# A change to a kernel

A Trainium2 kernel in raw Bass. Each change is traced through the code before it is run; then its result is given, and at the end why.

## The kernel

This version passes the check below. Parts that the changes do not touch are left out, as marked.

~~~python
from contextlib import ExitStack
import numpy as np
import concourse.bass as bass
from concourse import mybir
P = 128
D = 256
KH = D // P
WIDE = D + 16
PAIR = 2 * P
RING = 32
HALF = RING // 2
AHEAD = HALF // 2
TWO = 2
# ... lines 14 to 17 left out
BW = 2
SUPER = 18
COLS = 2 * SUPER
THIRDS = 3
SPAN = COLS // THIRDS
PARTS = 6
HEADS = 4
WIDTH = COLS // PARTS
BATCH = 8
TILE_ONES = BATCH + TWO
ALONE = 2 * TWO + BATCH
# ... lines 29 to 45 left out
def gnn(nc, x, src, dst, edge_weight, w1, b1, w2, b2, gamma, beta, eps_gin, w3, lists, stage_dram, z_dram, x1_dram, out):
    f32, i32, bf16 = mybir.dt.float32, mybir.dt.int32, mybir.dt.bfloat16
# ... lines 48 to 50 left out
    ds = bass.ds
    N, E = x.shape[0], src.shape[0]
    NT = -(-N // P)
    LAST = N - (NT - 1) * P
    NP, ROUNDS, PADP, NB = edge_sizes(E)
    ROWS = NB * P
    NBK, SPARE, ENTRIES = list_sizes(N, E)
    NB1 = NBK + 1
# ... lines 59 to 62 left out
    BUCKET = BW * P
    assert NT == NBK * BW and NS * SUPER <= ROWS and NBK + COLS * P // SLOTS <= P and 2 * NS + 4 == NT and (-(-CHUNKS // (2 * RING)) + 1) * RING <= ROWS + RING
    assert RING == 32 and BATCH == 8 and NT % 2 == 0 and GROUP * XBUFS <= RING
# ... lines 66 to 68 left out
    WORK = COLS * NBK // 2 + COLS * NBK // 4 + 2 * PARTS * WIDTH * P
    ZEROS = ENTRIES // (P * P)
    LG = NT - (NG - 1) * GROUP
    assert BUCKET * GROUP * P == 1 << 17 and EARLY % 2 == 0 and EARLY < NG - 3
    assert NG % 2 == 1 and NG > XBUFS and LG == 2 and (N - (NG - 1) * GROUP * P) % LG == 0
    ctx = ExitStack()
    with ctx:
        def sb(name, shape, dt):
            return ctx.enter_context(nc.sbuf_tensor(name, shape, dt))
        def sem(name):
            return ctx.enter_context(nc.semaphore(name))
        x_pair = sb("x_pair", [P, 2, 2, D], f32)
        z_pair = sb("z_pair", [P, 2, KH, 2 * P], f32)
        ring_rows = sb("ring", [P, RING, 2, WIDE], f32)
        ring = ring_rows[:, :, :, 0:D]
        summands = ring_rows[:, :, :, 0:D + 1]
        ring_self = ring_rows[:, :, :, D]
        srcT = sb("srcT", [P, ROWS + RING, 2], i32)
        dstT = sb("dstT", [P, ROWS, 2], f32)
        wT = sb("wT", [P, ROWS, 2], f32)
        selfT = sb("selfT", [P, ROWS, 2], f32)
# ... lines 90 to 102 left out
        bucket_i = sb("bucket_i", [P, COLS], i32)
        local_i = sb("local_i", [P, COLS], i32)
        pad = sb("pad", [P, COLS], f32)
        bucket_f = sb("bucket_f", [P, COLS], f32)
        row_total = sb("row_total", [P, THIRDS, NB1], bf16)
        within = sb("within", [P, COLS], f32)
        key = sb("key", [P, COLS], f32)
        runs_i = sb("runs_i", [P, NB1], i32)
        runs_to = sb("runs_to", [P, NB1], f32)
        run_at = sb("run_at", [P, NB1], f32)
        first_slot = sb("first_slot", [P, NB1], f32)
        many = sb("many", [P, NB1], f32)
        place_f = sb("place_f", [P, COLS], f32)
        place_i = sb("place_i", [P, COLS], i32)
        parts_i = sb("parts_i", [P, 2, COLS], i32)
# ... lines 118 to 120 left out
        ranks_f = sb("ranks_f", [P, THIRDS + 1, NB1], f32)
        slot_is = sb("slot_is", [P, 2, WIDTH, SLOTS], f32)
        filled = sb("filled", [P, NB1], f32)
        shifted = sb("shifted", [P, NB1 + 1], f32)
        jump = sb("jump", [P, NB1], f32)
        chosen = sb("chosen", [P, NB1], f32)
        taken = sb("taken", [P, NB1], f32)
        target_f = sb("target_f", [P, NS], f32)
        run_bucket = sb("run_bucket", [P, NS], f32)
        run_begin = sb("run_begin", [P, NS], f32)
        begin_row = sb("begin_row", [P, NB1], f32)
        region_i = sb("region_i", [P, NB1], i32)
        run_offset = sb("run_offset", [P, 1], f32)
        target = sb("target", [P, NS], i32)
        packed = sb("packed", [P, 2, 2 * SLOTS], f32)
        chunk_at = sb("chunk_at", [P, BLOCKS], f32)
# ... lines 137 to 149 stand in the diff
        idx = sb("idx", [P, RING, 2], i32)
        ident = sb("ident", [P, P], f32)
        self_term = sb("self_term", [P, P], f32)
        iota_f = sb("iota_f", [P, BUCKET], f32)
        part_i = sb("part_i", [P, 1], i32)
        part_f = sb("part_f", [P, 1], f32)
        iota_i = work[:, 0:BUCKET].bitcast(i32)
        limit_i = work[:, BUCKET:BUCKET + NT + 1].bitcast(i32)
        col_i = work[:, 2000:2000 + SPAN * SPAN].bitcast(i32).rearrange("p (a b) -> p a b", a=SPAN)
        limit = work[:, 3400:3400 + NT + 1]
        sweep_i = work[0:1, 3600:3600 + NT + 1].bitcast(i32)
        sweep_f = work[0:1, 3800:3800 + NT + 1]
        below = work[:, 512:512 + NB * 2 * NT].rearrange("p (b a t) -> p b a t", a=2, t=NT)
        ones = sb("ones", [P, 1], f32)
        zeros = sb("zeros", [1, 2 * D], bf16)
        unsorted_p = sb("unsorted_p", [P, 1], f32)
        row = work[0:1, 4000:4000 + 12 * (NT + 1)].rearrange("p (a t) -> p a t", a=12)
        row_i = work[0:1, 5200:5200 + 3 * NT].bitcast(i32).rearrange("p (a t) -> p a t", a=3)
        flag = sb("flag", [1, 3], f32)
        table = sb("table", [1, NT, 10], mybir.dt.uint16)
        sweeps = sb("sweeps", [1, 1], i32)
        w1s = sb("w1s", [P, KH, D], f32)
        w2s = sb("w2s", [P, KH, D], f32)
        w3s = work[:, 8704:8704 + KH * D].rearrange("p (k n) -> p k n", k=KH)
        cols = sb("cols", [P, 4, KH], f32)
# ... lines 175 to 177 left out
        agg = sb("agg", [P, 2, D], f32)
        aggT = sb("aggT", [P, KH, 2 * P], f32)
        hidT = sb("hidT", [P, KH, 2 * P], f32)
        zstats = sb("zstats", [P, KH, DUOS, 6], f32)
        zmv = sb("zmv", [P, KH, 2], f32)
        zsd = sb("zsd", [P, KH], f32)
        zrstd = sb("zrstd", [P, KH], f32)
        scale = sb("scale", [P, KH], f32)
        shift = sb("shift", [P, KH], f32)
        ring_flat = ring_rows[:, :, :, :].rearrange("p a c d -> p (a c d)")
        z_group = ring_flat[:, 0:XBUFS * GROUP * D].rearrange("p (g m f n) -> p g m f n", g=XBUFS, m=GROUP // 2, f=KH)
        x_group = ring_flat[:, XBUFS * GROUP * D:2 * XBUFS * GROUP * D].rearrange("p (g t d) -> p g t d", g=XBUFS, t=GROUP)
        zn = ones_flat[:, 0:2 * GROUP * D].rearrange("p (b f n) -> p b f n", b=2, f=KH)
# ... lines 191 to 195 left out
        ps = ctx.enter_context(nc.psum_tensor("ps", [P, 8, 512], f32))
        acc = [ps[:, b, 0:D] for b in range(2)]
        acc_wide = [ps[:, b, 0:D + 1] for b in range(2)]
# ... lines 199 to 202 left out
        p_rank = ps[:, 0, D + 1:D + 1 + (THIRDS + 1) * NB1].rearrange("p (q j) -> p q j", j=NB1)
# ... lines 204 to 210 left out
        bucket_nodes = flat[:, 0:BUCKET]
        p_base = flat[:, rest:rest + THIRDS * NB1].rearrange("p (q j) -> p q j", j=NB1)
        rest += THIRDS * NB1
        p_packed = flat[:, rest:rest + 2 * COLS].rearrange("p (f c) -> p f c", f=2)
        assert rest + 2 * COLS <= 1024
        p_counts = ps[0:1, 5, 0:2 * NT]
        p_unsorted = ps[:, 6, 0:1]
        member = work[:, 0:COLS * NBK // 2].bitcast(bf16).rearrange("p (c j) -> p c j", j=NBK)
        half_sum = work[:, COLS * NBK // 2:COLS * NBK // 2 + COLS * NBK // 4].bitcast(bf16).rearrange("p (q c j) -> p q c j", q=THIRDS, j=NBK)
        at_of_run = COLS * NBK // 2 + COLS * NBK // 4
        at_values = at_of_run + PARTS * WIDTH * P
        of_run = work[:, at_of_run:at_values].rearrange("p (b c n) -> p b c n", b=PARTS, n=P)
        values = work[:, at_values:at_values + PARTS * WIDTH * P].rearrange("p (b c n f) -> p b c n f", b=PARTS, n=SLOTS, f=2)
        assert at_values + PARTS * WIDTH * P == WORK and NS * 2 * SLOTS <= WORK
        all_runs = work[:, 0:NS * 2 * SLOTS].rearrange("p (s n) -> p s n", s=NS)
        rows2 = work[:, 0:BLOCKS * 2 * P].rearrange("p (b n f) -> p b n f", n=P, f=2)
        ring_f = ring_rows[:, :, :, :].rearrange("p a c d -> p (a c d)")
        assert BLOCKS * 2 * P <= NS * 2 * SLOTS and NS * 2 * SLOTS + 4 * P <= 8704 and RING * 2 <= 4 * P and LG <= 2
        EARLY_CHUNKS = 2 * RING
        p_keys = ps[:, 0, D:D + P]
        p_most = ps[0:1, 0, D + P:D + 2 * P]
        most = sb("most", [P, 1], f32)
        most_i = sb("most_i", [1, STEPS], i32)
        normed_by = sb("normed_by", [1, STEPS], mybir.dt.uint16)
        key_i = work[:, NS * 2 * SLOTS:NS * 2 * SLOTS + 4 * P].bitcast(i32)
        idx2 = srcT[:, :, :].rearrange("p r c -> p (r c)")
        into2 = dstT[:, :, :].rearrange("p r c -> p (r c)")
        w2T = wT[:, :, :].rearrange("p r c -> p (r c)")
        acc2 = [ps[:, b, :] for b in range(2)]
# ... lines 240 to 250 stand in the diff
        sumT = work[:, BW * D:2 * BW * D].rearrange("p (t k n) -> p t k n", t=BW, k=KH)
        one_list = NB * PAIR
        as_list = lambda of, at: of[:, at:at + one_list].rearrange("p (b e) -> p b e", b=NB)
        src_i = as_list(ring_f, HALF * 2 * WIDE).bitcast(i32)
        src_f = as_list(ring_f, HALF * 2 * WIDE + one_list)
        dst_i = as_list(ones_flat, 0).bitcast(i32)
        next_i = as_list(ones_flat, one_list).bitcast(i32)
        down_f = as_list(ones_flat, 2 * one_list)
        dst_f = as_list(work, NS * 2 * SLOTS)
        w_f = as_list(work, NS * 2 * SLOTS + one_list)
        assert NS * 2 * SLOTS + 2 * one_list <= WORK
# ... lines 262 to 274 left out
        s_setup = sem("s_setup")
# ... lines 276 to 331 left out
        s_chunks = sem("s_chunks")
# ... lines 333 to 345 left out
        s_landed2 = sem("s_landed2")
        s_onehot2 = sem("s_onehot2")
        s_added2 = sem("s_added2")
# ... lines 349 to 360 left out
        s_vn = sem("s_vn")
        s_y = sem("s_y")
        s_out = sem("s_out")
        s_passed = {e.engine: sem(f"s_passed_{n}") for n, e in (("dve", nc.vector), ("sp", nc.sync), ("pool", nc.gpsimd), ("act", nc.scalar), ("pe", nc.tensor))}
        block = ctx.enter_context(nc.Block())
        def entry(eng, j, columns):
            _, values = nc.values_load_multi_w_load_instructions(
# ... lines 368 to 376 stand in the diff
        FIRST_SLOT = XBUFS - (NG - XBUFS) % XBUFS
        def slot_of(g):
            return (g + FIRST_SLOT) & (XBUFS - 1)
        def x_tile(g, t):
            return x_group[:, ds(slot_of(g), 1), t, :].rearrange("p a d -> p (a d)")
# ... lines 382 to 388 stand in the diff
        def _(sp):
            def edges(to, of, count, at, s):
                rows, rest = divmod(count, PAIR)
                full = rows // P
                n = 0
                if full:
                    sp.dma_start(to[:, 0:full, :], of[at:at + full * P * PAIR].rearrange("(b p e) -> p b e", p=P, e=PAIR)).then_inc(s, 16)
                    n += 1
                if rows % P:
                    sp.dma_start(to[0:rows % P, full, :], of[at + full * P * PAIR:at + rows * PAIR].rearrange("(p e) -> p e", e=PAIR)).then_inc(s, 16)
                    n += 1
                if rest:
                    sp.dma_start(to[rows % P:rows % P + 1, rows // P, 0:rest], of[at + rows * PAIR:at + count].rearrange("(p e) -> p e", p=1)).then_inc(s, 16)
# ... lines 402 to 419 left out
            for t in range(0, NT, GROUP):
                n = min(GROUP, NT - t)
                sp.dma_start(x1_dram[t * P:(t + n) * P, :].rearrange("(t p) d -> p t d", p=P),
                             zero_row[:, :].unsqueeze(1).to_broadcast([P, n, D])).then_inc(s_x1_zero, 16)
            sp.wait_ge(s_table, 1)
            n_sweeps = sp.value_load(sweeps[0:1, 0:1], min_val=1, max_val=NT)
# ... lines 426 to 478 left out
            rounds2 = sp.value_load(rounds_i[0:1, 0:1], min_val=2, max_val=-(-CHUNKS // (2 * RING)))
            pairs2 = sp.value_load(rounds_i[0:1, 1:2], min_val=0, max_val=CHUNKS // 2)
            def load_idx2(row, h):
                sp.dma_start(idx[:, h * HALF:(h + 1) * HALF, :], srcT[:, ds(row + h * HALF, HALF), :]).then_inc(s_idx2[h], 16)
            def landed2(r, g):
                with sp.If(r * RING + g * TWO < pairs2):
                    sp.wait_ge(s_row2[g], r * (32 * TWO) + 32 * TWO)
                    sp.sem_inc(s_landed2, TWO)
# ... lines 487 to 501 left out
        def _(pool):
# ... lines 503 to 506 left out
            nc.gpsimd.memset(srcT[:, ROWS:ROWS + RING, :], 0).then_inc(s_fill, 1)
            nc.gpsimd.iota(part_i[:, :], pattern=[[0, 1]], base=0, channel_multiplier=1).then_inc(s_iota, 1)
            nc.gpsimd.iota(iota_i, pattern=[[1, BUCKET]], base=0, channel_multiplier=0).then_inc(s_iota, 1)
# ... lines 510 to 564 left out
            pool.wait_ge(s_chunks, 1)
# ... lines 566 to 581 left out
            _, normed = nc.values_load_multi_w_load_instructions(
# ... lines 583 to 599 left out
            with pool.Fori(1, rounds2) as r:
                for h in range(2):
                    pool.wait_ge(s_idx2[h], r * 16)
                    stand(pool)
                    for q in range(h * HALF, (h + 1) * HALF, TWO):
                        with pool.If(r * RING + q < pairs2):
                            pool.wait_ge(s_added2, r * RING + q + 2)
# ... lines 607 to 609 left out
        def _(dve):
            done = [0]
            def setup(ins):
                done[0] += 1
                ins.then_inc(s_setup, 1)
            def sync():
                dve.wait_ge(s_setup, done[0])
# ... lines 617 to 636 left out
            nc.vector.memset(zeros[:, :], 0.0).then_inc(s_const, 1)
# ... lines 638 to 649 left out
            lo, end, slo, send, new, tmp, rep, off = (row[0:1, k, 0:NT] for k in range(8))
# ... lines 651 to 719 left out
            def members(k):
# ... lines 721 to 724 left out
                nc.vector.tensor_scalar(bucket_i[:, :], src_k, 8, None, ALU.arith_shift_right).then_inc(s_sort, 1)
                nc.vector.tensor_scalar(local_i[:, :], src_k, BUCKET - 1, None, ALU.bitwise_and).then_inc(s_sort, 1)
                nc.vector.tensor_scalar(pad[:, :], dst_k, float(BIG), None, ALU.is_ge).then_inc(s_sort, 1)
# ... lines 728 to 758 left out
            def places(k, fore):
# ... lines 760 to 768 left out
                nc.vector.tensor_scalar(runs_i[:, :], total, float(SLOTS - 1), None, ALU.add).then_inc(s_sort, 1)
                after(k, n0 + 2)
                nc.vector.tensor_scalar(runs_i[:, :], runs_i[:, :], 6, None, ALU.arith_shift_right).then_inc(s_sort, 1)
                after(k, n0 + 3)
                nc.vector.tensor_tensor_scan(runs_to[:, :], many[:, :], runs_i[:, :], 0.0, ALU.mult, ALU.add).then_inc(s_sort, 1)
                after(k, n0 + 4)
                nc.vector.tensor_tensor(run_at[:, :], runs_to[:, :], runs_i[:, :], ALU.subtract).then_inc(s_sort, 1)
                after(k, n0 + 5)
                if fore:
                    nc.vector.scalar_tensor_tensor(out=first_slot[:, :], in0=runs_to[:, :], scalar=float(SLOTS), in1=total,
                                                   op0=ALU.mult, op1=ALU.subtract).then_inc(s_sort, 1)
                else:
                    nc.vector.tensor_scalar(first_slot[:, :], run_at[:, :], float(SLOTS), None, ALU.mult).then_inc(s_sort, 1)
# ... lines 782 to 784 left out
                nc.vector.tensor_tensor(shifted[:, 1:NB1 + 1], filled[:, :], first_slot[:, :], ALU.subtract).then_inc(s_sort, 1)
                after(k, n0 + 8)
                of_third(0)
                nc.vector.tensor_tensor(jump[:, :], shifted[:, 1:NB1 + 1], shifted[:, 0:NB1], ALU.subtract).then_inc(s_sort, 1)
                nc.vector.tensor_tensor(filled[:, :], filled[:, :], total, ALU.add).then_inc(s_sort, 1)
# ... lines 790 to 794 left out
                nc.vector.scalar_tensor_tensor(out=taken[:, :], in0=run_at[:, :], scalar=part_f[:, 0:1], in1=many[:, :],
                                               op0=ALU.is_le, op1=ALU.mult,
                                               accum_out=run_bucket[:, ds(k, 1)]).then_inc(s_sort, 1)
                nc.vector.scalar_tensor_tensor(out=within[:, :], in0=pad[:, :], scalar=float(P * SLOTS), in1=within[:, :],
# ... lines 799 to 810 left out
                nc.vector.tensor_scalar(parts_i[:, 0, :], place_i[:, :], 6, None, ALU.arith_shift_right).then_inc(s_sort, 1)
                nc.vector.tensor_scalar(parts_i[:, 1, :], place_i[:, :], SLOTS - 1, None, ALU.bitwise_and).then_inc(s_sort, 1)
# ... lines 813 to 822 left out
            def keyed(k, parts, tile=None):
                found = None
                for q in parts:
                    mine = slice(q * WIDTH, (q + 1) * WIDTH)
# ... lines 827 to 840 left out
            MAKES = slice(SHARED, SWEEP + 1)
            def ones_of_tile(j, bank, found):
                shared, new, head, m4, m2, off, sweep = found
                counted = sweep * RING + off
                base = tile_base[:, j:j + 1] if isinstance(j, int) else tile_base[:, ds(j, 1)]
                def equal(to, at, n):
                    at = nc.s_assert_within(at, 0, ROWS - n, skip_runtime_bounds_check_because=IN_RANGE)
                    return nc.vector.scalar_tensor_tensor(
                        out=to.rearrange("p b c n -> p (b c) n"),
# ... lines 850 to 855 left out
                equal(shared_of[bank], shared, 1).then_inc(s_onehot, 1)
                with dve.If(new < m4):
                    with dve.Fori(new, m4, 2 * TWO) as p:
# ... lines 859 to 862 left out
                with dve.If(m4 < head):
                    dve.wait_ge(s_added, m4 + counted + (TILE_ONES - TWO))
                    stand(dve)
                    equal(loop_of[:, 0:TWO], m4, TWO).then_inc(s_onehot, TWO)
                equal(heads_of[bank], head, BATCH)
                equal(last_of[bank], m2, 1).then_inc(s_onehot, TILE_ONES - 1)
            def z_stats(m):
                dve.wait_ge(s_z, m + 1)
                stand(dve)
                for f in range(KH):
# ... lines 873 to 875 left out
            setup(nc.vector.tensor_tensor(selfT[:, :, :], srcT[:, 0:ROWS, :], dstT[:, :, :], ALU.subtract))
# ... lines 877 to 879 left out
            sync()
            nc.vector.tensor_copy(selfT[:, PADP:PADP + RING, :], selfT[:, 0:RING, :]).then_inc(s_selves, 1)
            dve.wait_ge(s_selves, 1)
            setup(nc.vector.tensor_copy(p_iota, iota_f[:, 0:P]))
            sync()
            FLAT_ROWS = SPAN * NBK // NB1
            many_at = flat[:, 0:FLAT_ROWS * NB1].rearrange("p (b j) -> p b j", j=NB1)
# ... lines 887 to 905 stand in the diff
                setup(nc.vector.memset(shifted[:, NB1:NB1 + 1], 0.0))
                sync()
                setup(nc.vector.tensor_tensor(jump[:, :], shifted[:, 1:NB1 + 1], shifted[:, 0:NB1], ALU.subtract))
                sync()
                for n0 in range(0, NS, FLAT_ROWS):
                    for n in range(n0, min(n0 + FLAT_ROWS, NS)):
                        setup(nc.vector.scalar_tensor_tensor(out=many_at[:, n - n0, :], in0=iota_f[:, 0:NB1], scalar=run_bucket[:, n:n + 1],
                                                             in1=jump[:, :], op0=ALU.is_lt, op1=ALU.mult,
                                                             accum_out=run_begin[:, n:n + 1]))
                    sync()
                nc.vector.scalar_tensor_tensor(out=target[:, :], in0=target_f[:, :], scalar=run_offset[:, 0:1], in1=run_begin[:, :],
# ... lines 917 to 937 stand in the diff
                setup(nc.vector.memset(table2[0:1, 0:1, PREV2], 0))
                setup(nc.vector.tensor_copy(table2[0:1, 1:NBK, PREV2], first_pair[0:1, 0:NBK - 1]))
                sync()
                setup(nc.vector.tensor_tensor(taken[0:1, 0:NBK], first_pair[0:1, 0:NBK], batches_i[:, 2, :], ALU.subtract))
                sync()
                setup(nc.vector.tensor_copy(table2[0:1, :, M42], taken[0:1, 0:NBK]))
                for b0 in range(0, BLOCKS, FLAT_ROWS):
                    for b in range(b0, min(b0 + FLAT_ROWS, BLOCKS)):
                        setup(nc.vector.scalar_tensor_tensor(out=many_at[:, b - b0, :], in0=first_chunk[:, :], scalar=chunk_at[:, b:b + 1],
                                                             in1=jump[:, :], op0=ALU.is_le, op1=ALU.mult, accum_out=chunk_row[:, b:b + 1]))
# ... lines 948 to 954 stand in the diff
            def block(k, old, fore):
                members(k)
                if old >= 1:
                    second = keyed(k - 1, range(PARTS // 2), 2 * k + 1)
                else:
                    second = entry(dve, 2 * k + 1, MAKES)
# ... lines 961 to 975 left out
            setup(nc.vector.memset(filled[:, NBK:NB1], float(SPARE + P * SLOTS)))
# ... lines 977 to 993 left out
            for m in range(KH):
                nc.vector.bn_stats(zstats[:, m, DUOS - 1, :], z_pair[:, (DUOS - 1) % 2, m, 0:P + LAST]).then_inc(s_zst, 1)
            dve.wait_ge(s_zst, KH * DUOS)
            for m in range(KH):
# ... lines 998 to 1001 left out
            dve.wait_ge(s_bn, KH)
# ... lines 1003 to 1006 left out
            nc.vector.tensor_tensor(shift[:, :], cols[:, 3, :], shift[:, :], ALU.subtract).then_inc(s_affine, 1)
# ... lines 1008 to 1015 left out
            def add_group(g, size, half):
                for t in range(size):
# ... lines 1018 to 1020 left out
                    nc.vector.scalar_tensor_tensor(
                        out=mine, in0=mine, scalar=2.0, in1=ps[:, half * GROUP + t, 0:D], op0=ALU.mult, op1=ALU.add).then_inc(s_u, 1)
# ... lines 1023 to 1046 left out
            def early_indices():
# ... lines 1048 to 1052 left out
                nc.vector.tensor_scalar(idx[:, :, :].rearrange("p q c -> p (q c)"), key_i[:, 0:EARLY_CHUNKS], 8, None,
                                        ALU.arith_shift_right).then_inc(s_early, 1)
                setup(nc.vector.tensor_scalar(most_i[:, :], most_i[:, :], 17, None, ALU.arith_shift_right))
# ... lines 1056 to 1081 left out
            for n in range(N_INDICES):
                size = min(4, BLOCKS - 4 * n) * P
                mine = slice(4 * n * P, 4 * n * P + size)
                dve.wait_ge(s_rows2T, n + 1)
                setup(nc.vector.tensor_copy(key_i[:, 0:size], ps[:, 2 + n % 2, 0:size]))
                sync()
                setup(nc.vector.tensor_scalar(idx2[:, mine], key_i[:, 0:size], 8, None, ALU.arith_shift_right))
                sync()
# ... lines 1090 to 1096 stand in the diff
                        for c in range(2):
                            last = nc.vector.tensor_scalar(to[:, b, c, :], bucket_nodes, dstT[:, ds(at + b, 1), c], wT[:, ds(at + b, 1), c],
                                                           ALU.is_equal, ALU.mult)
                    last.then_inc(s_onehot2, n)
                with dve.If(new < m4):
                    dve.wait_ge(s_added2, prev_head + RING)
                    stand(dve)
                    for b in range(0, 2 * TWO, TWO):
                        weighted(loop2[:, b:b + TWO], new + b, TWO)
                with dve.If(new + 2 * TWO < m4):
                    with dve.Fori(new + 2 * TWO, m4, 2 * TWO) as p:
                        for b in range(0, 2 * TWO, TWO):
                            dve.wait_ge(s_added2, p + (b + RING - TWO))
                            weighted(loop2[:, b:b + TWO], p + b, TWO)
                with dve.If(m4 < head):
                    dve.wait_ge(s_added2, m4 + (RING - TWO))
                    stand(dve)
                    weighted(loop2[:, 0:TWO], m4, TWO)
                dve.wait_ge(s_added2, new + RING)
                stand(dve)
# ... lines 1117 to 1124 stand in the diff
                stand(dve)
                dve.wait_ge(s_conv, i + 1)
                nc.vector.scalar_tensor_tensor(out=mine, in0=p_conv[:, :, 0:D], scalar=0.0, in1=mine, op0=ALU.max, op1=ALU.add).then_inc(s_res, 1)
                dve.wait_ge(s_res, i + 1)
                stand(dve)
                for t in range(BW):
                    nc.vector.bn_stats(lstats[:, t, :], x1_bucket[:, ds(i & 7, 1), t, :].rearrange("p a d -> p (a d)")).then_inc(s_vst, 1)
                dve.wait_ge(s_vst, (i + 1) * BW)
                stand(dve)
                for t in range(BW):
                    nc.vector.bn_aggr(lmv[:, t, :], lstats[:, t, :]).then_inc(s_vmv, 1)
            def factors(i, late):
                mine = ds((i & 1) * BW, BW)
                dve.wait_ge(s_vsd, i + 1)
                if late:
                    dve.wait_ge(s_y, (i - 1) * BW)
                nc.vector.reciprocal(lrstd[:, mine], lsd[:, 0:BW]).then_inc(s_vrs, 1)
                dve.wait_ge(s_vrs, i + 1)
                stand(dve)
                nc.vector.scalar_tensor_tensor(out=lshift[:, mine], in0=lmv[:, 0:BW, 0], scalar=-1.0, in1=lrstd[:, mine],
# ... lines 1145 to 1166 left out
        def _(pe):
# ... lines 1168 to 1171 left out
            for k, (lists, casts) in enumerate(((src_f, 1), (dst_f, 2), (w_f, 0))):
                if casts:
                    pe.wait_ge(s_cast, casts)
                else:
                    pe.wait_ge(s_w, 16 * ((E // PAIR // P > 0) + (E // PAIR % P > 0) + (E % PAIR > 0)))
                for c in range(2):
                    for b0 in range(0, NB, 4):
# ... lines 1179 to 1181 left out
                        for b in range(b0, b0 + n):
                            last = nc.tensor.transpose(ps[:, banks[n_bank % 4], (b - b0) * P:(b - b0 + 1) * P],
                                                       lists[:, b, c * P:(c + 1) * P], ident[:, :])
                        last.then_inc(s_turned, 1)
# ... lines 1186 to 1195 left out
            def own(k, t, to):
                pe.wait_ge(s_x_pair, k * 16 + (32 if isinstance(k, int) and k == DUOS - 1 else 16))
                nc.tensor.matmul(to, self_term[:, :], x_pair[:, ds(k & 1, 1), t, :].rearrange("p a d -> p (a d)"),
                                 start=False, stop=True).then_inc(s_acc, 1)
            def sum_tile(j, bank, others):
                new, head, m4, m2, off, sweep, end, low, rep = entry(pe, j, slice(NEW, REP + 1))
# ... lines 1202 to 1206 left out
                wide = acc_wide[bank]
                nc.tensor.matmul(wide, zeros[0:1, 0:P], zeros[0:1, 0:D + 1], start=True, stop=False).then_inc(s_added, TILE_ONES)
                def add(p, ones_of, n):
                    for b in range(n):
                        for c in range(2):
                            last = nc.tensor.matmul(wide, ones_of[:, b, c, :], summands[:, ds((p + b) & (RING - 1), 1), c, :].rearrange("p a d -> p (a d)"),
                                                    start=False, stop=False)
                            if b == n - 1 and c == 0:
                                last.then_inc(s_entered, n)
                    return last
                with pe.If(rep > 0):
                    pe.wait_ge(s_onehot, new + counted + 1)
# ... lines 1219 to 1227 left out
                with pe.If(m4 < head):
                    pe.wait_ge(s_landed, m4 + first + TWO)
                    pe.wait_ge(s_onehot, m4 + counted + (TWO + 1))
                    add(m4, loop_of[:, 0:TWO], TWO).then_inc(s_added, TWO)
                pe.wait_ge(s_onehot, head + counted + TILE_ONES)
                pe.wait_ge(s_landed, low + first)
                stand(pe)
                for g in range(HEADS):
                    if g == HEADS // 2:
                        pe.wait_ge(s_landed, end + first)
# ... lines 1238 to 1243 left out
            def turn(m, t):
# ... lines 1245 to 1247 left out
                for k in range(KH):
                    last = nc.tensor.transpose(p_aggT[:, (2 * k + t) * P:(2 * k + t + 1) * P], agg[:, t, k * P:(k + 1) * P], ident[:, :])
                last.then_inc(s_agg_turned, 1)
            def hidden(m, halves=range(KH)):
# ... lines 1252 to 1255 left out
                for f in halves:
                    for k in range(KH):
                        last = nc.tensor.matmul(p_hid[:, f * 2 * P:(f + 1) * 2 * P], w1s[:, k, f * P:(f + 1) * P], aggT[:, k, :],
                                                start=(k == 0), stop=(k == KH - 1))
                if KH - 1 in halves:
                    last.then_inc(s_hid, 1)
            def output(m, halves=range(KH)):
# ... lines 1263 to 1266 left out
                for f in halves:
                    for k in range(KH):
                        last = nc.tensor.matmul(p_out[:, f * 2 * P:(f + 1) * 2 * P], w2s[:, k, f * P:(f + 1) * P], hidT[:, k, :],
                                                start=(k == 0), stop=(k == KH - 1))
                if KH - 1 in halves:
                    last.then_inc(s_zp, 1)
            def ranks(k):
                pe.wait_ge(s_member, k + 1)
                nc.tensor.matmul(p_rank[:, 0:THIRDS, :], after_bf[:, :], row_total[:, :, :], start=False, stop=True, skip_group_check=True)
                for later in range(1, THIRDS + 1):
                    last = nc.tensor.matmul(p_rank[:, later:THIRDS + 1, :], ones_bf[:, :], row_total[:, 0:THIRDS + 1 - later, :],
                                            start=False, stop=True, skip_group_check=True)
                last.then_inc(s_rank, 1)
            def pack(k, first, last_one):
                for q in range(first, last_one):
                    pe.wait_ge(s_values, PARTS * k + q + 1)
                    for c in range(WIDTH):
                        last = nc.tensor.matmul(p_pack, of_run[:, q, c, :], values[:, q, c, :, :].rearrange("p n f -> p (n f)"),
                                                start=(q == 0 and c == 0), stop=(q == PARTS - 1 and c == WIDTH - 1),
                                                skip_group_check=True)
                    last.then_inc(s_quarter, 1)
# ... lines 1288 to 1333 left out
            pe.sem_inc(s_added2, RING)
# ... lines 1335 to 1347 left out
            def turn_group(g, size, half, first):
# ... lines 1349 to 1352 left out
                for t in range(size):
                    for m in range(KH):
                        last = nc.tensor.transpose(ps[:, half * GROUP + t, m * P:(m + 1) * P],
                                                   zn[:, half, m, 0:size * P].rearrange("p (n t) -> p t n", t=size)[:, t, :], ident[:, :])
                    last.then_inc(s_znT, 1)
# ... lines 1358 to 1370 left out
            def turn_lists():
                pe.wait_ge(s_rows2, 16 * (BLOCKS - 1))
                for column in range(2):
                    for m in range(N_INDICES):
# ... lines 1375 to 1377 left out
                        elif n >= N_INDICES + 2:
                            pe.wait_ge(s_list2, n - 1 - N_INDICES)
                        for b in range(4 * m, min(4 * m + 4, BLOCKS)):
                            last = nc.tensor.transpose(ps[:, 2 + n % 2, (b - 4 * m) * P:(b - 4 * m + 1) * P],
                                                       rows2[:, b, :, column], ident[:, :])
                        last.then_inc(s_rows2T, 1)
            turn_lists()
# ... lines 1385 to 1394 stand in the diff
                    for b in range(n):
                        for c in range(2):
                            for t in range(BW):
                                last = nc.tensor.matmul(to[:, t * D:(t + 1) * D], ones_of[:, b, c, t * P:(t + 1) * P],
                                                        ring[:, ds((p + b) & (RING - 1), 1), c, :].rearrange("p a d -> p (a d)"),
                                                        start=False, stop=True, skip_group_check=True)
                    last.then_inc(s_added2, n)
                with pe.If(new < m4):
                    with pe.Fori(new, m4, 2 * TWO) as p:
                        for b in range(0, 2 * TWO, TWO):
                            add(p + b, loop2[:, b:b + TWO], TWO)
                with pe.If(m4 < head):
                    add(m4, loop2[:, 0:TWO], TWO)
                for g in range(HEADS):
# ... lines 1409 to 1416 stand in the diff
                for t in range(BW):
                    last = nc.tensor.matmul(to[:, t * D:(t + 1) * D], diagonal[:, bank, t, :],
                                            x1_bucket[:, ds(j & 7, 1), t, :].rearrange("p a d -> p (a d)"),
                                            start=False, stop=True, skip_group_check=True)
                last.then_inc(s_acc2, 1)
            def turn2(i):
                pe.wait_ge(s_sum2, i + 1)
                for t in range(BW):
                    for k in range(KH):
                        last = nc.tensor.transpose(p_sumT[:, t, k * P:(k + 1) * P], summed2[:, t, k * P:(k + 1) * P], ident[:, :])
                last.then_inc(s_sum2_turned, 1)
            def conv(i, tiles=range(BW)):
# ... lines 1429 to 1432 left out
                for t in tiles:
                    for k in range(KH):
                        last = nc.tensor.matmul(p_conv[:, t, 0:D], sumT[:, t, k, :], w3s[:, k, :], start=(k == 0), stop=(k == KH - 1))
                if BW - 1 in tiles:
                    last.then_inc(s_conv, 1)
            def bucket(j, bank, n):
# ... lines 1439 to 1441 left out
                def part_b():
                    if n >= 2:
                        conv(j - 2, [1])
                def part_c():
                    if n >= 1:
                        turn2(j - 1)
# ... lines 1448 to 1453 stand in the diff
                bucket(2 * h, 0, 2)
                bucket(2 * h + 1, 1, 2)
            if NBK % 2:
                bucket(NBK - 1, 0, 2)
            conv(NBK - 2)
            turn2(NBK - 1)
            conv(NBK - 1)
        @block.scalar
        def _(act):
            with nc.allow_non_contiguous_dma(reason="the first 16 chunks' indices, 8 KB, once"):
                act.dma_start(idx[:, 0:AHEAD, :].rearrange("p q c -> p (q c)"),
                              src[0:AHEAD * PAIR].rearrange("(n p) -> p n", p=P)).then_inc(s_first, 16)
# ... lines 1466 to 1469 left out
            for to, of in ((w1s, w1), (w2s, w2)):
                act.dma_start(to[:, :, :], of.rearrange("(k p) n -> p k n", p=P)).then_inc(s_weights, 16)
# ... lines 1472 to 1476 left out
            for to in (srcT, dstT, wT):
                for c in range(2):
                    for b0 in range(0, NB, 4):
                        n = min(4, NB - b0)
                        act.wait_ge(s_turned, n_bank + 1)
                        nc.scalar.activation(to[:, b0 * P:(b0 + n) * P, c], ps[:, banks[n_bank % 4], 0:n * P], ACT.Copy).then_inc(s_lists, 1)
                        n_bank += 1
                if to is srcT:
                    act.wait_ge(s_lists, n_bank)
                    for c in range(2):
                        nc.scalar.activation(to[:, PADP:PADP + RING, c], to[:, 0:RING, c], ACT.Copy).then_inc(s_wrap, 1)
            def summed(m, t):
# ... lines 1489 to 1492 left out
                nc.scalar.activation(self_weight[:, ds(2 * m + t, 1)], acc_wide[t][:, D:D + 1], ACT.Copy)
# ... lines 1494 to 1497 left out
            def hidden_out(m):
                act.wait_ge(s_hid, m + 1)
                for f in range(KH):
                    last = nc.scalar.activation(hidT[:, f, :], p_hid[:, f * 2 * P:(f + 1) * 2 * P], ACT.Relu, bias=cols[:, 0, f:f + 1])
                last.then_inc(s_hidT, 1)
            def z_out(m):
                if not (isinstance(m, int) and m < 2):
                    act.wait_ge(s_zst, m * KH - KH)
                    stand(act)
                act.wait_ge(s_zp, m + 1)
                for f in range(KH):
                    last = nc.scalar.activation(z_pair[:, ds(m & 1, 1), f, :].rearrange("p a n -> p (a n)"),
                                                p_out[:, f * 2 * P:(f + 1) * 2 * P], ACT.Identity, bias=cols[:, 1, f:f + 1])
                last.then_inc(s_z, 1)
# ... lines 1512 to 1585 left out
            act.wait_ge(s_bn, KH)
# ... lines 1587 to 1640 left out
            def sums_out(j, bank):
                act.wait_ge(s_acc2, j + 1)
                nc.scalar.activation(summed2.rearrange("p t d -> p (t d)"), acc2[bank], ACT.Copy).then_inc(s_sum2, 1)
            def turned2(i):
                act.wait_ge(s_sum2_turned, i + 1)
                nc.scalar.activation(sumT.rearrange("p t k n -> p t (k n)"), p_sumT[:, :, 0:D], ACT.Copy).then_inc(s_sum2T, 1)
            def deviations_v(i):
                act.wait_ge(s_vmv, (i + 1) * BW)
                nc.scalar.activation(lsd[:, 0:BW], lmv[:, 0:BW, 1], ACT.Sqrt, bias=norm_eps[:, 0:1]).then_inc(s_vsd, 1)
# ... lines 1650 to 1655 left out
            def store(i):
                act.wait_ge(s_y, (i + 1) * BW)
# ... lines 1658 to 1667 left out
            def load_x1(i):
# ... lines 1669 to 1671 left out
                act.dma_start(x1_bucket[:, ds(i & 7, 1), :, :].rearrange("p a t d -> p (a t) d"),
                              x1_dram[ds(i * (BW * P), BW * P), :].rearrange("(t p) d -> p t d", p=P)).then_inc(s_x1_in, 16)
            def diagonals(j, bank):
                for t in range(BW):
                    last = nc.scalar.activation(diagonal[:, bank, t, :], ident[:, :], ACT.Copy, scale=self_weight[:, ds(j * BW + t, 1)])
                last.then_inc(s_diagonal, 1)
# ... lines 1678 to 1728 left out
~~~

## The check

Each version is built for the chip and then run in the instruction-level simulator with its race detector on. The run must end, and the outputs must be finite and agree with the reference within bounds. A version can fail by a data race, a semaphore race, a deadlock, NaN or inf, wrong values, a read of memory that it has not written, or a refusal by the build. The simulator fills memory that was never written with NaN and refuses most reads of bytes that still belong to an earlier tile.

## Change 1, to the kernel above

~~~diff
--- before.py
+++ after.py
@@ -137,13 +137,15 @@
         chunk_at_i = sb("chunk_at_i", [P, BLOCKS], i32)
         chunk_row = sb("chunk_row", [P, BLOCKS], f32)
         chunk_row_i = sb("chunk_row_i", [P, BLOCKS], i32)
-        pairs_i = sb("pairs_i", [P, NB1], i32)
+        chunks_i = sb("chunks_i", [P, NB1], i32)
+        ends_i = sb("ends_i", [1, 3, NB1], i32)
         first_chunk = sb("first_chunk", [P, NB1], f32)
-        pairs_to = sb("pairs_to", [P, NB1], f32)
-        first_pair = sb("first_pair", [P, NB1], f32)
-        batches_i = sb("batches_i", [1, 3, NBK], i32)
+        chunks_to = sb("chunks_to", [P, NB1], f32)
+        first_pair = sb("first_pair", [1, NB1], f32)
+        body_to = sb("body_to", [1, 2, NBK], f32)
+        batches_i = sb("batches_i", [1, 4, NBK], i32)
         rounds_i = sb("rounds_i", [1, 2], i32)
-        table2 = sb("table2", [1, NBK, 6], mybir.dt.uint16)
+        table2 = sb("table2", [1, NBK, 8], mybir.dt.uint16)
         work = sb("work", [P, WORK], f32)
         zero_row = sb("zero_row", [P, D], f32)
         all_ones = work[:, 3200:3200 + P]
@@ -240,11 +242,12 @@
         p_sumT = ps[:, 2:4, :]
         p_conv = ps[:, 4:6, :]
         at_ones = 2 * BW * D
-        ones2 = work[:, at_ones:at_ones + (ALONE + 1) * 2 * BUCKET].rearrange("p (b c n) -> p b c n", c=2, n=BUCKET)
+        ones2 = work[:, at_ones:at_ones + (ALONE + 2) * 2 * BUCKET].rearrange("p (b c n) -> p b c n", c=2, n=BUCKET)
         loop2 = ones2[:, 0:2 * TWO]
         heads2 = ones2[:, 2 * TWO:ALONE]
         last2 = ones2[:, ALONE:ALONE + 1]
-        assert at_ones + (ALONE + 1) * 2 * BUCKET <= 8704 and 8704 + KH * D <= WORK
+        border2 = ones2[:, ALONE + 1:ALONE + 2]
+        assert at_ones + (ALONE + 2) * 2 * BUCKET <= 8704 and 8704 + KH * D <= WORK
         x1_bucket = ones_flat[:, 0:8 * BW * D].rearrange("p (i t d) -> p i t d", t=BW, d=D)
         diagonal = ones_flat[:, 8 * BW * D:8 * BW * D + 2 * BW * P].rearrange("p (b t n) -> p b t n", b=2, t=BW)
         summed2 = work[:, 0:BW * D].rearrange("p (t d) -> p t d", t=BW)
@@ -368,9 +371,9 @@
                 table[0:1, ds(j, 1), columns].rearrange("a t f -> a (t f)"), engines=[eng.engine], min_val=0, max_val=MOST,
                 skip_runtime_bounds_check_because=IN_RANGE)
             return values
-        def entry2(eng, j):
+        def entry2(eng, j, columns):
             _, values = nc.values_load_multi_w_load_instructions(
-                table2[0:1, ds(j, 1), :].rearrange("a t f -> a (t f)"), engines=[eng.engine], min_val=0, max_val=ROWS,
+                table2[0:1, ds(j, 1), columns].rearrange("a t f -> a (t f)"), engines=[eng.engine], min_val=0, max_val=ROWS,
                 skip_runtime_bounds_check_because=IN_RANGE2)
             return values
         N_INDICES = -(-BLOCKS // 4)
@@ -382,7 +385,7 @@
         def stand(eng):
             eng.sem_inc(s_passed[eng.engine], 1)
         SHARED, NEW, HEAD, M4, M2, OFF, SWEEP, END, LOW, REP = range(10)
-        NEW2, M42, HEAD2, M22, END2, PREV2 = range(6)
+        PREV2, NEW2, M42, HEAD2, M22, BODY2, END2, ODD2 = range(8)
         MOST = max(ROUNDS * NT, PADP, TILE_ONES * NT)
         assert MOST < 1 << 16
         @block.sync
@@ -887,19 +890,18 @@
             def bucket_regions():
                 after(NS, 0)
                 setup(nc.vector.tensor_scalar(region_i[:, :], filled[:, :], float(2 * SLOTS + PAIR - 1), None, ALU.add))
-                setup(nc.vector.tensor_scalar(pairs_i[:, :], filled[:, :], float(PAIR - 1), None, ALU.add))
+                setup(nc.vector.tensor_scalar(chunks_i[:, :], filled[:, :], 1.0, float(P - 1), ALU.max, ALU.add))
                 sync()
                 setup(nc.vector.tensor_scalar(region_i[:, :], region_i[:, :], 8, None, ALU.arith_shift_right))
-                setup(nc.vector.tensor_scalar(pairs_i[:, :], pairs_i[:, :], 8, None, ALU.arith_shift_right))
+                setup(nc.vector.tensor_scalar(chunks_i[:, :], chunks_i[:, :], 7, None, ALU.arith_shift_right))
                 sync()
                 setup(nc.vector.tensor_tensor_scan(runs_to[:, :], many[:, :], region_i[:, :], 0.0, ALU.mult, ALU.add))
-                setup(nc.vector.tensor_tensor_scan(pairs_to[:, :], many[:, :], pairs_i[:, :], 0.0, ALU.mult, ALU.add))
+                setup(nc.vector.tensor_tensor_scan(chunks_to[:, :], many[:, :], chunks_i[:, :], 0.0, ALU.mult, ALU.add))
                 sync()
                 setup(nc.vector.tensor_tensor(begin_row[:, :], runs_to[:, :], region_i[:, :], ALU.subtract))
-                setup(nc.vector.tensor_tensor(first_pair[:, :], pairs_to[:, :], pairs_i[:, :], ALU.subtract))
+                setup(nc.vector.tensor_tensor(first_chunk[:, :], chunks_to[:, :], chunks_i[:, :], ALU.subtract))
                 sync()
                 setup(nc.vector.tensor_scalar(begin_row[:, :], begin_row[:, :], 2.0, 2.0, ALU.mult, ALU.add))
-                setup(nc.vector.tensor_scalar(first_chunk[:, :], first_pair[:, :], 2.0, None, ALU.mult))
                 sync()
             def run_targets():
                 setup(nc.vector.tensor_scalar(shifted[:, 1:NBK + 1], begin_row[:, 0:NBK], float(P), None, ALU.mult))
@@ -917,21 +919,36 @@
                                                op0=ALU.add, op1=ALU.add).then_inc(s_targets, 1)
             def chunk_rows():
                 setup(nc.vector.tensor_tensor(shifted[:, 1:NB1 + 1], begin_row[:, :], first_chunk[:, :], ALU.subtract))
+                setup(nc.vector.tensor_scalar(ends_i[:, 0, :], first_chunk[0:1, :], 1.0, None, ALU.add))
+                setup(nc.vector.tensor_scalar(ends_i[:, 1, :], chunks_to[0:1, :], 1.0, None, ALU.add))
+                setup(nc.vector.tensor_copy(ends_i[:, 2, :], chunks_to[0:1, :]))
+                sync()
+                setup(nc.vector.tensor_tensor(jump[:, :], shifted[:, 1:NB1 + 1], shifted[:, 0:NB1], ALU.subtract))
+                setup(nc.vector.tensor_scalar(ends_i[:, 0:2, :], ends_i[:, 0:2, :], 1, None, ALU.arith_shift_right))
+                setup(nc.vector.tensor_scalar(ends_i[:, 2, :], ends_i[:, 2, :], 1, None, ALU.bitwise_and))
+                sync()
+                setup(nc.vector.tensor_tensor(taken[0:1, 0:NBK], ends_i[:, 1, 0:NBK], ends_i[:, 0, 0:NBK], ALU.subtract))
+                setup(nc.vector.tensor_copy(first_pair[:, :], ends_i[:, 0, :]))
+                setup(nc.vector.tensor_copy(table2[0:1, :, END2], ends_i[:, 1, 0:NBK]))
+                setup(nc.vector.tensor_copy(table2[0:1, :, ODD2], ends_i[:, 2, 0:NBK]))
+                sync()
+                setup(nc.vector.tensor_scalar(batches_i[:, 3, :], taken[0:1, 0:NBK], -1.0, 0.0, ALU.add, ALU.max))
                 setup(nc.vector.tensor_scalar(rounds_i[:, 0:1], first_pair[0:1, NBK:NB1], float(RING - 1), float(2 * RING), ALU.add, ALU.max))
                 setup(nc.vector.tensor_copy(rounds_i[:, 1:2], first_pair[0:1, NBK:NB1]))
-                setup(nc.vector.tensor_scalar(batches_i[:, 0, :], pairs_i[0:1, 0:NBK], 1, None, ALU.arith_shift_right))
                 setup(nc.vector.tensor_copy(table2[0:1, :, NEW2], first_pair[0:1, 0:NBK]))
-                setup(nc.vector.tensor_copy(table2[0:1, :, END2], pairs_to[0:1, 0:NBK]))
-                sync()
-                setup(nc.vector.tensor_tensor(jump[:, :], shifted[:, 1:NB1 + 1], shifted[:, 0:NB1], ALU.subtract))
+                sync()
+                setup(nc.vector.tensor_scalar(batches_i[:, 0, :], batches_i[:, 3, :], 1, None, ALU.arith_shift_right))
+                setup(nc.vector.tensor_tensor(body_to[:, 0, :], first_pair[0:1, 0:NBK], batches_i[:, 3, :], ALU.add))
                 setup(nc.vector.tensor_scalar(rounds_i[:, 0:1], rounds_i[:, 0:1], 5, None, ALU.arith_shift_right))
+                sync()
+                setup(nc.vector.tensor_copy(table2[0:1, :, BODY2], body_to[:, 0, :]))
                 setup(nc.vector.tensor_scalar(chosen[0:1, 0:NBK], batches_i[:, 0, :], 2.0, float(BATCH), ALU.mult, ALU.min))
-                setup(nc.vector.scalar_tensor_tensor(out=pairs_to[0:1, 0:NBK], in0=batches_i[:, 0, :], scalar=2.0, in1=first_pair[0:1, 0:NBK],
+                setup(nc.vector.scalar_tensor_tensor(out=body_to[:, 1, :], in0=batches_i[:, 0, :], scalar=2.0, in1=first_pair[0:1, 0:NBK],
                                                      op0=ALU.mult, op1=ALU.add))
                 sync()
                 setup(nc.vector.scalar_tensor_tensor(out=batches_i[:, 1, :], in0=batches_i[:, 0, :], scalar=2.0, in1=chosen[0:1, 0:NBK],
                                                      op0=ALU.mult, op1=ALU.subtract))
-                setup(nc.vector.tensor_tensor(first_pair[0:1, 0:NBK], pairs_to[0:1, 0:NBK], chosen[0:1, 0:NBK], ALU.subtract))
+                setup(nc.vector.tensor_tensor(first_pair[0:1, 0:NBK], body_to[:, 1, :], chosen[0:1, 0:NBK], ALU.subtract))
                 sync()
                 setup(nc.vector.tensor_scalar(batches_i[:, 2, :], batches_i[:, 1, :], TWO, None, ALU.bitwise_and))
                 setup(nc.vector.tensor_copy(table2[0:1, :, HEAD2], first_pair[0:1, 0:NBK]))
@@ -948,7 +965,7 @@
                     sync()
                 setup(nc.vector.tensor_tensor(chunk_row_i[:, :], chunk_row[:, :], chunk_at[:, :], ALU.add))
                 sync()
-                nc.vector.tensor_copy(table2[0:1, :, M22], pairs_to[0:1, 0:NBK]).then_inc(s_chunks, 1)
+                nc.vector.tensor_copy(table2[0:1, :, M22], body_to[:, 1, :]).then_inc(s_chunks, 1)
             def regions_and_targets():
                 bucket_regions()
                 run_targets()
@@ -1090,7 +1107,7 @@
                 nc.vector.scalar_tensor_tensor(out=into2[:, mine], in0=idx2[:, mine], scalar=-float(BUCKET),
                                                in1=ps[:, 2 + n % 2, 0:size], op0=ALU.mult, op1=ALU.add).then_inc(s_keys2, 1)
             def steps2(j):
-                new, m4, head, m2, end, prev_head = entry2(dve, j)
+                prev_head, new, m4, head, m2, body, end = entry2(dve, j, slice(PREV2, END2 + 1))
                 def weighted(to, p, n):
                     at = nc.s_assert_within(p, 0, ROWS - n, skip_runtime_bounds_check_because=IN_RANGE2)
                     for b in range(n):
@@ -1117,8 +1134,10 @@
                 for g in range(HEADS):
                     with dve.If(head + (2 * g + 1) < m2):
                         weighted(heads2[:, 2 * g:2 * g + TWO], head + 2 * g, TWO)
-                with dve.If(m2 < end):
+                with dve.If(m2 < body):
                     weighted(last2, m2, 1)
+                with dve.If(body < end):
+                    weighted(border2, body, 1)
             def finish(i):
                 mine = x1_bucket[:, ds(i & 7, 1), :, :].rearrange("p a t d -> p (a t) d")
                 dve.wait_ge(s_x1_in, i * 16 + 16)
@@ -1385,10 +1404,11 @@
             pe.wait_ge(s_u, NT)
             pe.wait_ge(s_chunks, 1)
             pe.wait_ge(s_w3, 16)
+            def clear(to):
+                nc.tensor.matmul(to, zeros[0:1, 0:P], zeros[0:1, :], start=True, stop=True)
             def sum_bucket(j, bank, others):
-                new, m4, head, m2, end, _ = entry2(pe, j)
-                to = acc2[bank]
-                nc.tensor.matmul(to, zeros[0:1, 0:P], zeros[0:1, :], start=True, stop=True)
+                new, m4, head, m2, body, end, odd = entry2(pe, j, slice(NEW2, ODD2 + 1))
+                to, following = acc2[bank], acc2[1 - bank]
                 def add(p, ones_of, n):
                     pe.wait_ge(s_landed2, p + n)
                     pe.wait_ge(s_onehot2, p + n)
@@ -1409,8 +1429,23 @@
                     with pe.If(head + (2 * g + 1) < m2):
                         add(head + 2 * g, heads2[:, 2 * g:2 * g + TWO], TWO)
                     others[g]()
-                with pe.If(m2 < end):
+                with pe.If(m2 < body):
                     add(m2, last2, 1)
+                clear(following)
+                with pe.If(body < end):
+                    pe.wait_ge(s_landed2, body + 1)
+                    pe.wait_ge(s_onehot2, body + 1)
+                    def border(into, c):
+                        for t in range(BW):
+                            last = nc.tensor.matmul(into[:, t * D:(t + 1) * D], border2[:, 0, c, t * P:(t + 1) * P],
+                                                    ring[:, ds(body & (RING - 1), 1), c, :].rearrange("p a d -> p (a d)"),
+                                                    start=False, stop=True, skip_group_check=True)
+                        return last
+                    with pe.If(odd > 0):
+                        border(following, 1)
+                    with pe.If(odd < 1):
+                        border(to, 1)
+                    border(to, 0).then_inc(s_added2, 1)
                 pe.wait_ge(s_diagonal, j + 1)
                 pe.wait_ge(s_x1_in, j * 16 + 16)
                 stand(pe)
@@ -1448,6 +1483,7 @@
                 def part_d():
                     pass
                 sum_bucket(j, bank, [part_a, part_b, part_c, part_d])
+            clear(acc2[0])
             bucket(0, 0, 0)
             bucket(1, 1, 1)
             with pe.Fori(1, NBK // 2) as h:
~~~

### Trace

1. Hunks in order.
   - Allocations: `pairs_i`/`pairs_to` become `chunks_i`/`chunks_to`. `ends_i`, `body_to` and a fourth row of `batches_i` are new, `first_pair` shrinks to one partition, and `table2` grows to 8 columns.
   - `border2` is added as slot 13 of `ones2` in `work`.
   - `entry2` takes a column slice, and the column constants are renumbered.
   - `bucket_regions` counts chunks of 128, at least one per bucket.
   - `chunk_rows` derives NEW2, END2, ODD2, BODY2, HEAD2 and M22.
   - `steps2` writes `border2`.
   - `sum_bucket` stops clearing its own bank, clears the other PSUM bank late, and adds the border pair to one or both banks.
   - `clear(acc2[0])` is issued before bucket 0.

2. Space in `work`. `at_ones` is 2*2*256 = 1024 and each slot is 2*256 = 512 words. `border2` covers 1024+13*512 = 7680 to 8192. The assert asks for 8192 <= 8704, where `w3s` starts, so the new slot misses the weights. New allocations elsewhere are tiny. Of the earlier tenants, `all_runs`, `rows2` and `key_i` end at or below 8704 and are finished before the one-hots start; `border2` is written later than `loop2`/`heads2` of the same bucket.

3. Chunk arithmetic, by hand. Take filled = 300, 0, 128, 500. `max 1, +127, >>7` gives chunks 3, 1, 1, 4; `chunks_to` is 3, 4, 5, 9; `first_chunk` is 0, 3, 4, 5.
   - NEW = (first+1)>>1 = 0, 2, 2, 3. END = (to+1)>>1 = 2, 2, 3, 5. ODD = 1, 0, 1, 1.
   - BODY = NEW + max(END-NEW-1, 0) = 1, 2, 2, 4.
   - Bucket 0 has body pair 0 and border pair 1, chunks 2 and 3; chunk 3 is bucket 1's. Bucket 1 has no pair, since its only chunk came through the border. Bucket 2 has border pair 2, chunks 4 and 5, and chunk 5 is bucket 3's. Bucket 3 has body pair 3 and border pair 4.
   - Could a pair span three buckets? The minimum of one chunk rules that out. NEW of the next bucket always equals END, so the pair counts stay contiguous.

4. Does an entry fall in a row that was never filled? Chunks read ceil(f/128) rows, a subset of the old 2*ceil(f/256), except f = 0, which reads one row of a region of (0+383)>>8 = 1 pair of rows. Twice the region minus the chunks is 1 or 2 (f=128: 2-1; f=129: 4-2; f=385: 6-4), while the old difference reached 2 as well, so the largest displacement in the stage is not raised. `list_sizes` and the zero fill are left out; the printed bound shows no growth.

5. Order inside `chunk_rows`. `ends_i` writes, `sync()`, then `jump` and in-place shifts on disjoint rows, `sync()`, then `taken`, `first_pair`, END2 and ODD2, `sync()`, then `batches_i[3]`, `rounds_i` and NEW2. After another `sync()`, `batches_i[0]` and `body_to[0]` are made; another, then BODY2, `chosen` and `body_to[1]`. Is `first_pair` overwritten too early? The subtraction into it follows a `sync()` after `body_to[1]`, its last reader; NEW2 and `rounds_i` read it before that. M22 comes from `body_to[1]`. All these sources and outputs are SBUF, with values below 2^24, exact in VectorE's fp32.

6. Table layout. DVE takes slice 0:7 and unpacks prev, new, m4, head, m2, body, end. PE takes 1:8 and unpacks new, m4, head, m2, body, end, odd. Both are seven names in the order of `range(8)`. Every column has a writer; PREV2 still has its memset and shifted copy. The visible s_chunks increment still follows the last `sync()`.

7. Body split. With 11 body pairs: batches 5, m2 = new+10, chosen 8, head = new+2, `batches_i[1]` = 2, &2 = 2, m4 = new. Then add(m4) takes 2, heads 8, last 1 and border 1, so 12 pairs. With zero body pairs head = m2 = new and only the border runs. PE and DVE use the same bounds, so `s_onehot2` and `s_added2` each advance by END-NEW.

8. Reuse of `border2`. DVE in bucket j waits `s_added2 >= new + RING`, with the semaphore preset to RING, then stands. `new` is END of j-1, so that bucket's border pair is counted. The count comes on `border(to, 0)`, issued after the matmuls with c=1; the Trainium skill (TensorE: Matmul & The Clock Gate) states that MATMULs complete in program order, so both border readers are done. The same increment frees the ring slot for the gather, whose wait is r*RING+q+2.

9. Bank hazard: does `clear(following)` hit a bank that ScalarE is reading? In bucket j, following holds bucket j-1, read by `sums_out(j-1)`, which raises `s_sum2` to j. `part_c` runs as others[2], before the clear, and calls `turn2(j-1)`, which waits `s_sum2 >= j`. Bucket 1 waits 1; bucket 2 waits 2 before clearing bank 1; the last waits NBK-1. Bucket 0 has n=0 and no such wait, but banks 0 and 1 have no earlier bucket in them and `s_u >= NT` precedes. The transposed lists use banks 2 and 3. This closes on a completion increment, not on issue.

10. Does the moved clear lose sums? Bank 1 is cleared in bucket 0, then receives bucket 0's odd chunk, then bucket 1's adds with `start=False`. Bucket 1 clears only bank 0, after bucket 0 was read out. The Trainium skill (PSUM — Partial Sum Buffer) says a start matmul clears its whole bank's bits and writes set them; the 512-column zeros matmul sets all of them, so later adds accumulate. The banks alternate 0,1 through the `Fori` and an odd final bucket takes 0, matching.

11. Last bucket: an odd final chunk sends the spare bucket's chunk into a bank that is never read out. `pairs2` is (first_chunk[NBK]+1)>>1, equal to END of NBK-1, so that pair is loaded. No PE count is left short.

12. Deadlock: the border waits `s_landed2`/`s_onehot2` >= body+1. DVE issues border one-hots right after `last2`, needing only PE's bucket j-1; ring depth is 32 and landing goes in twos. A total of 5 pairs lands 6, and body+1 = 5 is met. Two waits stand before nested `If`s without a `stand`; they still precede every border matmul on the PE sequencer, and exactly one of odd > 0 and odd < 1 runs.

13. Local keys: `into2` is the key modulo 256, so the border one-hot needs no bucket number; with odd > 0, c=1 uses node positions of the following bucket. Weights travel in `wT` alike.

14. The riskiest access is the late zeroing of the other bank, closed by `turn2(j-1)` waiting on `s_sum2`. No fault was found; the remaining risk lies in unprinted size constants and the builder's handling of nested branches. The forecast is a pass.

Verdict before the run: it passes the check (chance of passing: 82 in 100).

### Result

The version passed the check. It also gave the right result on a Trainium2 chip.

## Why change 1 passed

A near version failed with a data race:

~~~text
RaceCondition: Single-core race (core 0)
WRITE(body_to) without proper synchronization with prior op READ(body_to) which is DVE instruction #3229, but this WRITE is only synchronized with DVE instructions through #3228.
Prior Instruction I-5334 : DVE TensorCopy wait:S[s_setup]>=152 out=[dt.uint16@table2_set+5:[[392, 1], [8, 49]]] in=[dt.float32@body_to_set:[[49, 1], [1, 49]]]  update:S[s_setup]++1
[cut]
~~~

From that version to this one (the hunks that bear on the fault; one other is left out):

~~~diff
--- before.py
+++ after.py
@@ -143,5 +143,5 @@
         chunks_to = sb("chunks_to", [P, NB1], f32)
         first_pair = sb("first_pair", [1, NB1], f32)
-        body_to = sb("body_to", [1, NBK], f32)
+        body_to = sb("body_to", [1, 2, NBK], f32)
         batches_i = sb("batches_i", [1, 4, NBK], i32)
         rounds_i = sb("rounds_i", [1, 2], i32)
@@ -939,15 +939,15 @@
                 sync()
                 setup(nc.vector.tensor_scalar(batches_i[:, 0, :], batches_i[:, 3, :], 1, None, ALU.arith_shift_right))
-                setup(nc.vector.tensor_tensor(body_to[:, :], first_pair[0:1, 0:NBK], batches_i[:, 3, :], ALU.add))
+                setup(nc.vector.tensor_tensor(body_to[:, 0, :], first_pair[0:1, 0:NBK], batches_i[:, 3, :], ALU.add))
                 setup(nc.vector.tensor_scalar(rounds_i[:, 0:1], rounds_i[:, 0:1], 5, None, ALU.arith_shift_right))
                 sync()
-                setup(nc.vector.tensor_copy(table2[0:1, :, BODY2], body_to[:, :]))
+                setup(nc.vector.tensor_copy(table2[0:1, :, BODY2], body_to[:, 0, :]))
                 setup(nc.vector.tensor_scalar(chosen[0:1, 0:NBK], batches_i[:, 0, :], 2.0, float(BATCH), ALU.mult, ALU.min))
-                setup(nc.vector.scalar_tensor_tensor(out=body_to[:, :], in0=batches_i[:, 0, :], scalar=2.0, in1=first_pair[0:1, 0:NBK],
+                setup(nc.vector.scalar_tensor_tensor(out=body_to[:, 1, :], in0=batches_i[:, 0, :], scalar=2.0, in1=first_pair[0:1, 0:NBK],
                                                      op0=ALU.mult, op1=ALU.add))
                 sync()
                 setup(nc.vector.scalar_tensor_tensor(out=batches_i[:, 1, :], in0=batches_i[:, 0, :], scalar=2.0, in1=chosen[0:1, 0:NBK],
                                                      op0=ALU.mult, op1=ALU.subtract))
-                setup(nc.vector.tensor_tensor(first_pair[0:1, 0:NBK], body_to[:, :], chosen[0:1, 0:NBK], ALU.subtract))
+                setup(nc.vector.tensor_tensor(first_pair[0:1, 0:NBK], body_to[:, 1, :], chosen[0:1, 0:NBK], ALU.subtract))
                 sync()
                 setup(nc.vector.tensor_scalar(batches_i[:, 2, :], batches_i[:, 1, :], TWO, None, ALU.bitwise_and))
~~~

The near version broke at `body_to` in `chunk_rows`. Between one pair of `sync()` calls, VectorE copies it into the BODY2 column of `table2`, and a later `scalar_tensor_tensor` writes the M22 values. Only `chosen` stands between them, and `setup` only increments `s_setup`. The waiting is done by `sync()`.

The passing version declares `body_to` as `[1, 2, NBK]`. The copy reads `body_to[:, 0, :]` and the later write goes to `body_to[:, 1, :]`, so the bytes are disjoint and need no wait.

In the near version both used `body_to[:, :]`. The message names `READ(body_to)` as DVE instruction #3229, a TensorCopy from `body_to_set` to `table2_set+5`, after `wait:S[s_setup]>=152`. It says the write is synchronized only through #3228. The write's own id is cut. The `scalar_tensor_tensor` is the only printed write to `body_to` that follows this read.

The deciding rule shows in the message: even on one VectorE queue, a write after an earlier instruction's read of the same bytes needs a completion wait that covers the read, or an explicit drain. Splitting the rows removes the overlap instead of adding a wait.

The new PSUM clear holds separately: `turn2(j - 1)` waits on `s_sum2` before `clear(following)`. The near version was not run on a chip, as far as shown. The passing one gave the right result there.

The trace in hindsight. Step 5 met the deciding buffer, and its order and rows are right, but it tested only `first_pair` for early overwriting. It never said that `body_to[0]` is read in the same interval in which `body_to[1]` is written. Steps 8 to 10 close the larger risks: `border2` reuse and the other bank's clear.

Step 12 is false in "needing only PE's bucket j-1". In a long bucket the DVE loop at p = new+4, b = 0 waits for new+4+30 = new+34, which is two pairs of bucket j beyond the preset 32. PE can add those first, so no cycle follows.

Step 4 rested on the left-out `list_sizes` and fill. The pass settles the size constants and the nested branches for this input.

To carry over. When one scratch row is reused for a second quantity, check each read of the first against the next write within the same stretch between waits, even on one VectorE queue. Separate rows, a completion wait or an explicit drain must stand between them for this checker.
